# A change to a kernel

A Trainium2 kernel in raw Bass. Each change is traced through the code before it is run; then its result is given, and at the end why.

## The inputs

The reference program's inputs, by name, type and shape:

~~~text
x: float32 [128, 32, 256]
ctx_1024: float32 [128, 257, 256]
L0_xattn_Wq: float32 [256, 256]
L0_xattn_bq: float32 [256]
L0_xattn_Wk: float32 [256, 256]
L0_xattn_bk: float32 [256]
L0_xattn_Wv: float32 [256, 256]
L0_xattn_bv: float32 [256]
L0_xattn_Wo: float32 [256, 256]
L0_xattn_bo: float32 [256]
L0_attn_w_Q: float32 [256, 256]
L0_attn_w_K: float32 [256, 256]
L0_attn_w_V: float32 [256, 256]
L0_ffn_router_w: float32 [8, 256]
L0_ffn_w_gate: float32 [8, 512, 256]
L0_ffn_w_up: float32 [8, 512, 256]
L0_ffn_w_down: float32 [8, 256, 512]
L1_xattn_Wq: float32 [256, 256]
L1_xattn_Wo: float32 [256, 256]
L1_attn_W_qkv: float32 [256, 3072]
L1_attn_W_out: float32 [1024, 256]
L1_ffn_weight: float32 [256, 256]
~~~

## The kernel

This version passes the check below. Parts that the changes do not touch are left out, as marked.

~~~python
from contextlib import ExitStack
import numpy as np
import concourse.bass as bass
from concourse import mybir
F32 = mybir.dt.float32
F32R = mybir.dt.float32r
BF16 = mybir.dt.bfloat16
U32 = mybir.dt.uint32
I32 = mybir.dt.int32
ALU = mybir.AluOpType
ACT = mybir.ActivationFunctionType
AX_X = mybir.AxisListType.X
P = 128
B, T, D = 128, 32, 256
S = 257
# ... lines 16 to 19 left out
G = B * T // P
GPS = 4
# ... lines 22 to 27 left out
HG = 4
# ... lines 29 to 33 left out
CHUNK, ROUTE_STEPS = 16, 12
# ... lines 35 to 50 left out
    def at(self, *event):
        assert self.events[self.raised] == event, (self.name, self.events[self.raised], event)
        self.raised += 1
        return self.sem, self.by
class Engine:
    def __init__(self, do):
        self.do, self.seen = do, {}
    def wait_ge(self, count, *event):
        value = count.value[event]
        if self.seen.get(count.name, 0) < value:
            self.do.wait_ge(count.sem, value)
            self.seen[count.name] = value
class Ring:
    def __init__(self, tiles):
        self.tiles, self.n, self.emptied, self.holds = tiles, 0, [None] * len(tiles), {}
    def take(self, what, count, *event):
        slot = self.n % len(self.tiles)
        self.n += 1
        before, self.emptied[slot] = self.emptied[slot], (count, *event)
        self.holds[what] = self.tiles[slot]
        return self.tiles[slot], before
    def __getitem__(self, what):
        return self.holds[what]
class NormSignals:
    def __init__(self, count, name, tags):
        on_act = [t for t in tags if t in ("s0", "moe")]
        self.stats, self.aggr = (count(f"{name}_{n}", grid(tags, range(SG), range(GPS))) for n in ("stats", "aggr"))
        self.var, self.rstd, self.xn = (count(f"{name}_{n}", grid(tags, range(SG))) for n in ("var", "rstd", "xn"))
        self.mean, self.shift = (count(f"{name}_{n}", grid(on_act, range(SG))) for n in ("mean", "shift"))
        self.T = count(f"{name}_T", grid(tags, range(SG), range(KD)))
class Signals:
    def __init__(self, nc, stack):
# ... lines 83 to 92 left out
        for tag, names in (("x0", "kvqo"), ("s0", "qkv"), ("moe", ("router",)), ("x1", "qo"),
                           ("s1", ("qkv0", "qkv1", "qkv2", "out"))):
            for n in names:
                self.w_in[tag, n] = count(f"w_in_{tag}_{n}", [(i,) for i in range(pieces_of(tag, n))], 16)
        pieces = [(tag, n, i) for tag, n in self.w_in if n not in ("o", "router") and tag != "s0" for i in range(pieces_of(tag, n))]
# ... lines 98 to 116 left out
        self.t_xT, self.s_x0 = count("t_xT", grid(s, k)), count("s_x0", grid(g))
# ... lines 118 to 120 left out
        self.s_v = count("s_v", grid(("s1",), g, half))
# ... lines 122 to 128 left out
        self.plan = count("plan", [*grid(("scan",), range(6)), ("place",), ("tiles",), *grid(("ends",), range(4)), *grid((
            "all_places", "at_own", "slot", "tile_f", "tile", "row", "passed", "owner", "w_at", "over", "pair", "second",
# ... lines 131 to 141 left out
        self.r_qkv_ps = count("r_qkv_ps", [(n, i, c) for n in g for i, c in ((0, 0), (0, 1), (1, 0), (1, 1), (2, 0), (2, 1))])
# ... lines 143 to 147 left out
        self.bit_w_in, self.bit_w, self.bit_sum = count("bit_w_in", [()], 16), count("bit_w", grid(range(6))), count("bit_sum", [()])
# ... lines 149 to 177 left out
class Weight(Split):
    def __init__(self, nc, stack, s, tag, name, dram, stages):
        shape = list(dram.shape)
        super().__init__(nc, stack, f"w_{name}_{tag}", [P, int(np.prod(shape[1:]))])
# ... lines 182 to 184 left out
    def load(self, sp):
        for i, stage in enumerate(self.stages):
            sp.do.dma_start(stage[:, 0:self.columns], self.dram[:, i * self.columns:(i + 1) * self.columns]).then_inc(
                *self.s.w_in[self.tag, self.name].at(i))
    def split_hi(self, act):
        for i, stage in enumerate(self.stages):
            c = slice(i * self.columns, (i + 1) * self.columns)
            act.wait_ge(self.s.w_in[self.tag, self.name], len(self.stages) - 1)
            act.do.activation(self.hi[:, c], stage[:, 0:self.columns], ACT.Copy).then_inc(*self.s.w_hi.at(self.tag, self.name, i))
    def split_lo(self, dve):
        for i, stage in enumerate(self.stages):
            c = slice(i * self.columns, (i + 1) * self.columns)
            dve.wait_ge(self.s.w_in[self.tag, self.name], len(self.stages) - 1)
            dve.wait_ge(self.s.w_hi, self.tag, self.name, i)
            dve.do.tensor_tensor(self.lo[:, c], stage[:, 0:self.columns], self.hi[:, c].bitcast(F32), ALU.subtract).then_inc(
                *self.s.w_lo.at(self.tag, self.name, i))
# ... lines 201 to 206 left out
class LayerNorm:
    def __init__(self, nc, stack, s, tag, X, consts, dest, buffers=1, on_act=False):
        self.s, self.tag, self.X, self.consts, self.dest = s, tag, X, consts, dest
        self.c, self.on_act = s.norms[tag], on_act
        t = lambda n, shape: stack.enter_context(nc.sbuf_tensor(f"ln_{n}_{tag}", shape, F32))
# ... lines 212 to 219 left out
    def take_stats(self, dve, i, j):
        c, tag = self.c, self.tag
        dve.do.bn_stats(self.stats[:, j, :], self.X[:, GPS * i + j, :]).then_inc(*c.stats.at(tag, i, j))
        dve.wait_ge(c.stats, tag, i, j)
        dve.do.bn_aggr(self.mv[:, j, :], self.stats[:, j, :]).then_inc(*c.aggr.at(tag, i, j))
        if j == GPS - 1:
            dve.wait_ge(c.aggr, tag, i, j)
            if self.on_act and i:
                dve.wait_ge(c.shift, tag, i - 1)
            dve.do.tensor_scalar(self.var[:, :], self.mv[:, :, 1], LN_EPS, None, ALU.add).then_inc(*c.var.at(tag, i))
            if self.on_act:
                dve.do.tensor_scalar(self.minus_mean[:, :], self.mv[:, :, 0], -1.0, None, ALU.mult).then_inc(*c.mean.at(tag, i))
    def root(self, pool, i):
        c, tag = self.c, self.tag
        pool.wait_ge(c.var, tag, i)
        if self.on_act and i:
            pool.wait_ge(c.xn, tag, i - 1)
        pool.do.tensor_tensor(self.rstd[:, :], self.var[:, :], self.consts["minus_half"][:, :], ALU.pow).then_inc(*c.rstd.at(tag, i))
        if self.on_act:
            pool.wait_ge(c.rstd, tag, i)
            pool.wait_ge(c.mean, tag, i)
            pool.do.tensor_tensor(self.shift[:, :], self.minus_mean[:, :], self.rstd[:, :], ALU.mult).then_inc(*c.shift.at(tag, i))
    def scale(self, dve, i):
        c, tag = self.c, self.tag
        dve.wait_ge(c.rstd, tag, i)
        if i >= len(self.xn):
            dve.wait_ge(c.T, tag, i - len(self.xn), KD - 1)
        for j in range(GPS):
            ins = dve.do.tensor_scalar(self.rows(i)[:, j, :], self.X[:, GPS * i + j, :], self.mv[:, j, 0:1],
                                       self.rstd[:, j:j + 1], ALU.subtract, ALU.mult)
        ins.then_inc(*c.xn.at(tag, i))
    def scale_on_act(self, act, i):
        c, tag = self.c, self.tag
        act.wait_ge(c.shift, tag, i)
        if i >= len(self.xn):
            act.wait_ge(c.T, tag, i - len(self.xn), KD - 1)
        for j in range(GPS):
            ins = act.do.activation(self.rows(i)[:, j, :], self.X[:, GPS * i + j, :], ACT.Identity, bias=self.shift[:, j:j + 1],
                                    scale=self.rstd[:, j:j + 1])
        ins.then_inc(*c.xn.at(tag, i))
# ... lines 260 to 266 left out
    def turn(self, pe, i, k, ring):
        bank, emptied = ring.take(("xT", i, k), self.s.xT_lo, self.tag, i, k)
        self.turn_to(pe, i, k, bank, emptied)
    def at(self, t, i, k):
        return t[:, k, :] if t.shape[2] == GPS * P else t[:, k, i * GPS * P:(i + 1) * GPS * P]
# ... lines 272 to 284 left out
class CrossAttention:
    def __init__(self, nc, stack, s, tag, X, ctx, consts, mats, biases, first, share=None, y_out=None):
        self.s, self.tag, self.X, self.ctx, self.consts, self.biases, self.first = s, tag, X, ctx, consts, biases, first
        self.share, self.y_out = share, y_out
        def sb(name, shape, dt=F32):
            return stack.enter_context(nc.sbuf_tensor(f"{name}_{tag}", shape, dt))
        def split(name, shape):
            return Split(nc, stack, f"{name}_{tag}", shape)
        self.xT = split("xT", [P, KD, GPS * P])
        self.ln = LayerNorm(nc, stack, s, tag, X, consts, self.xT)
# ... lines 295 to 314 left out
        self.v_out = [nc.dram_tensor(f"v_out{i}_{tag}", (P, HG * SB * (XD + 1)), F32, kind="Internal").ap()
                      for i in range(4)] if self.v_is_k else None
        self.y_in = sb("y_in", [P, 2, GPS, D]) if y_out is not None else None
        self.ps = stack.enter_context(nc.psum_tensor(f"ps_score_{tag}", [P, HG, 512], F32))
        self.banks = Ring([stack.enter_context(nc.psum_tensor(f"ps_{i}_{tag}", [P, 512], F32)) for i in range(3)])
        self.ps_v = stack.enter_context(nc.psum_tensor(f"ps_v_{tag}", [P, 2, HG, XD + 1], F32))
    def sync(self, sp):
# ... lines 322 to 360 left out
        for n in self.of_ctx:
            self.w[n].load(sp)
        load_ctx(0)
        if self.first:
            load_constants, load_x = self.first
            load_constants(sp)
            self.w["q"].load(sp)
# ... lines 368 to 388 left out
    def tensor(self, pe):
        s, tag, w, banks = self.s, self.tag, self.w, self.banks
        def project_q(n, m):
            bank, emptied = banks.take(("q", n, m), s.q, tag, n, m, 1)
# ... lines 393 to 398 left out
        def project_k(b, m):
            bank, emptied = banks.take(("k", b, m), s.k, tag, b, m)
# ... lines 401 to 409 left out
        def project_v(b, j):
            bank, emptied = banks.take(("v", b, j), s.v, tag, b, j)
# ... lines 412 to 441 left out
        def turn_weighed(p):
            bank, emptied = banks.take(("weighed", p), s.attn, tag, p)
# ... lines 444 to 447 left out
        def project_out(a):
            out = [banks.take(("o", 2 * a + c), s.x_out, tag, 2 * a + c) for c in range(2)]
# ... lines 450 to 454 left out
            for r in range(HG):
                for c, (bank, _) in enumerate(out):
# ... lines 457 to 493 left out
    def scalar(self, act):
        s, tag, banks = self.s, self.tag, self.banks
        def q(n, m):
# ... lines 497 to 501 left out
            for x in range(2):
                act.do.activation(self.q[n % 2][:, m, :, x, :], banks["q", n, m][:, :].rearrange("p (s q) -> p s q", q=T),
                                  ACT.Identity, bias=self.bq[:, m, x:x + 1] if self.biases else 0.0,
                                  scale=self.consts["pair_scale"][:, x:x + 1]).then_inc(*s.q.at(tag, n, m, x))
# ... lines 506 to 532 left out
        for n in self.of_ctx:
            self.w[n].split_hi(act)
        for b in range(2):
            ctx_hi(b)
        for n in self.of_x:
            self.w[n].split_hi(act)
# ... lines 539 to 559 left out
    def vector(self, dve):
        s, tag, banks = self.s, self.tag, self.banks
        def find_max(b, half):
# ... lines 563 to 566 left out
            dve.do.tensor_reduce(self.neg_max[b % 2][:, r], self.ps[:, r, 0:S], AX_X, ALU.max, negate=True).then_inc(
# ... lines 568 to 599 left out
        def keep_attn(p):
# ... lines 601 to 605 left out
            if self.biases:
                dve.do.tensor_tensor(out, src, self.biases["v"][:, :].unsqueeze(2).to_broadcast([P, HG, T]), ALU.add).then_inc(
# ... lines 608 to 610 left out
        def add_out(g):
            dve.wait_ge(s.o_ps, tag, g // 2)
            dve.do.tensor_tensor(self.X[:, g, :], self.X[:, g, :], banks["o", g][:, 0:D], ALU.add).then_inc(*s.x_out.at(tag, g))
# ... lines 614 to 624 left out
        for n in self.of_ctx:
            self.w[n].split_lo(dve)
# ... lines 627 to 633 left out
        if self.y_in:
            dve.wait_ge(s.y_in, 0, 1)
            for n in range(2):
                for j in range(GPS):
                    ins = dve.do.scalar_tensor_tensor(out=self.X[:, j, :], in0=self.y_in[:, n, j, :], scalar=self.share[:, n, j:j + 1],
                                                      in1=self.X[:, j, :], op0=ALU.mult, op1=ALU.add)
                ins.then_inc(*s.y_first.at(n))
                dve.wait_ge(s.y_first, n)
        for j in range(GPS):
            self.ln.take_stats(dve, 0, j)
        for n in self.of_x:
            self.w[n].split_lo(dve)
        dve.wait_ge(s.pad, tag)
        turn_v(0)
        self.ln.scale(dve, 0)
# ... lines 649 to 653 left out
        for i in range(B + self.lag + 4):
            n, j = i // BPS + 1, i % BPS
            a, rest = divmod(i - self.lag - 10, BPS // 2)
            if not rest and a >= 0:
                add_out(2 * a)
                add_out(2 * a + 1)
# ... lines 660 to 675 left out
            if n < SG and j in (5, 6):
# ... lines 677 to 679 left out
                for half in range(GPS // 2):
                    self.ln.take_stats(dve, n, (j - 5) * (GPS // 2) + half)
            if n < SG and j == 7:
                self.ln.scale(dve, n)
    def gpsimd(self, pool):
# ... lines 685 to 693 left out
        def add_y(i, step):
# ... lines 695 to 700 left out
            else:
# ... lines 702 to 704 left out
                pool.do.tensor_tensor(self.X[:, g, :], self.X[:, g, :], y, ALU.add).then_inc(*(s.y_added if n else s.y_half).at(i))
# ... lines 706 to 711 left out
        self.ln.root(pool, 0)
        ctx_lo(2)
        for i in range(B + self.lag + 4):
# ... lines 715 to 717 left out
            if n < SG and j == 6:
                self.ln.root(pool, n)
# ... lines 720 to 724 left out
            if self.biases and not rest and a >= 0:
                for g in (2 * a, 2 * a + 1):
                    pool.wait_ge(s.x_out, tag, g)
                    pool.do.tensor_tensor(self.X[:, g, :], self.X[:, g, :], self.biases["o"][:, :], ALU.add).then_inc(
# ... lines 729 to 734 left out
class SelfSoftmax:
    def __init__(self, s, tag, order, tiles, score, scale, bound):
        self.s, self.tag, self.order, self.t, self.score, self.scale, self.bound = s, tag, order, tiles, score, scale, bound
# ... lines 738 to 741 left out
    def scores(self, pe, g, q_k):
        s, tag, R = self.s, self.tag, self.order.R
        if g:
            if self.bound is None:
# ... lines 746 to 753 left out
    def exponent(self, act, g):
        s, tag, e = self.s, self.tag, g % 2
        act.wait_ge(s.s_shift, tag, g)
        act.do.activation(self.t["prob"][e][:, :], self.t["shifted"][e][:, :], ACT.Exp,
                          scale=self.scale if self.bound is None else 1.0).then_inc(*s.s_exp.at(tag, g))
    def softmax(self, dve, g):
# ... lines 760 to 767 left out
        if self.bound is not None:
            for r in range(R):
                ins = dve.do.scalar_tensor_tensor(out=self.cell(t["shifted"][e][:, :])[:, r], in0=self.score[:, r], scalar=self.scale,
# ... lines 771 to 774 left out
        dve.do.tensor_reduce(self.stat(t["neg_max"][e][:, :]), src, AX_X, ALU.max, negate=True).then_inc(*s.s_max.at(tag, g))
        dve.wait_ge(s.s_max, tag, g)
        dve.do.tensor_tensor(self.cell(t["shifted"][e][:, :]), src,
                             self.stat(t["neg_max"][e][:, :]).unsqueeze(3).to_broadcast([P, R, NH, T]), ALU.add).then_inc(
# ... lines 779 to 783 left out
        dve.do.tensor_reduce(t["sums"][e][:, :], t["prob"][e][:, :].rearrange("p (h q) -> p h q", q=T), AX_X, ALU.add).then_inc(
# ... lines 785 to 790 left out
    def weigh(self, pe, g, out, v, dv):
        s, tag, probT = self.s, self.tag, self.t["probT"][g % 2]
        pe.wait_ge(s.s_probT, tag, g)
        for h in range(H):
            c0 = self.order.column[h]
            for b in range(BPG):
                rows = slice(b * T, (b + 1) * T)
                ins = pe.do.matmul(out[rows, h, :], probT[rows, c0:c0 + T], v[rows, h * dv:(h + 1) * dv], start=True, stop=True)
        ins.then_inc(*s.s_pv.at(tag, g))
# ... lines 800 to 809 left out
        at, self.free = self.free, self.free + -(-int(np.prod(shape[1:])) * 4 // 32) * 32
        assert self.free <= self.end
        return self.nc.alloc_sbuf_tensor_at(name, shape, F32, offset=at)
class SelfAttention0:
    def __init__(self, nc, stack, s, X, consts, mats, w):
# ... lines 815 to 817 left out
        self.ln = LayerNorm(nc, stack, s, "s0", X, consts, None, 2, on_act=True)
# ... lines 819 to 827 left out
        self.add = [sb(f"add{i}", [P, D]) for i in range(2)]
# ... lines 829 to 832 left out
    def load(self, sp):
        for n in "qkv":
            sp.do.dma_start(self.w[n][:, :, :], self.mats[n]).then_inc(*self.s.w_in["s0", n].at(0))
# ... lines 836 to 846 left out
    def turn(self, pe, i, k, banks):
        bank, emptied = banks.take(("xT", i, k), self.s.t_xT, i, k)
# ... lines 849 to 854 left out
    def project(self, pe, i, name, m, banks):
        bank, emptied = banks.take((name, i, m), self.s.t_kept[name], "s0", i, m)
# ... lines 857 to 863 left out
    def keep_q(self, act, i, m, banks):
# ... lines 865 to 868 left out
        for x in range(2):
            ins = act.do.activation(self.q[i % 2][:, m, :, x, :], banks["q", i, m][:, :].rearrange("p (n q) -> p n q", q=T), ACT.Copy,
                                    scale=self.consts["pair_scale"][:, x:x + 1])
# ... lines 872 to 900 left out
    def find_max(self, dve, g):
# ... lines 902 to 904 left out
        dve.do.tensor_reduce(self.neg_max[e][:, :, :], src, AX_X, ALU.max, negate=True).then_inc(*s.s_max.at("s0", g))
# ... lines 906 to 908 left out
        dve.do.tensor_tensor(self.shifted[e][:, :, :, :], src, self.neg_max[e][:, :, :].unsqueeze(3).to_broadcast([P, HG, BPG, T]),
                             ALU.add).then_inc(*s.s_shift.at("s0", g))
# ... lines 911 to 923 left out
    def weigh(self, pe, g):
        s, i = self.s, g // GPS
        pe.wait_ge(s.t_v_placed[i % 2], i, HG - 1)
        pe.wait_ge(s.s_probT, "s0", g)
        if g >= 2:
            pe.wait_ge(s.s_out, "s0", g - 2)
        out = self.weighed(g)
        for r in range(HG):
            for b in range(BPG):
                ins = pe.do.matmul(out[b * T:(b + 1) * T, r * HG:(r + 1) * HG, :], self.probT[g % 2][:, r, b, :],
                                   self.v_wide[i % 2][:, :, r, g % GPS * BPG + b, :], start=True, stop=True)
        ins.then_inc(*s.s_pv.at("s0", g))
    def normalise(self, dve, g):
        s, e, src = self.s, g % 2, self.weighed(g)
        dve.wait_ge(s.s_pv, "s0", g)
        dve.do.reciprocal(self.inv[e][:, :], src[:, :, XD]).then_inc(*s.s_inv.at("s0", g))
        if g >= 2:
            dve.wait_ge(s.s_x0, g - 2)
        dve.wait_ge(s.s_inv, "s0", g)
        dve.do.tensor_tensor(self.add[e][:, :].rearrange("p (h d) -> p h d", d=XD), src[:, :, 0:XD],
                             self.inv[e][:, :].unsqueeze(2).to_broadcast([P, H, XD]), ALU.mult).then_inc(*s.s_out.at("s0", g))
    def add_out(self, pool, g):
        pool.wait_ge(self.s.s_out, "s0", g)
        pool.do.tensor_tensor(self.X[:, g, :], self.X[:, g, :], self.add[g % 2][:, :], ALU.add).then_inc(*self.s.s_x0.at(g))
class Router:
    def __init__(self, nc, stack, s, X, consts, mats, kept, xn_out):
# ... lines 950 to 952 left out
        self.router = sb("router", [P, KD, E])
        self.ln = LayerNorm(nc, stack, s, "moe", X, consts, None, 2, on_act=True)
# ... lines 955 to 958 left out
    def load(self, sp):
        sp.do.dma_start(self.router[:, :, :], self.mats["router"]).then_inc(*self.s.w_in["moe", "router"].at(0))
# ... lines 961 to 964 left out
    def scale(self, act, i):
        if i >= 2:
            act.wait_ge(self.s.xn_left[i % 2], i - 2)
        self.ln.scale_on_act(act, i)
    def turn(self, pe, i, k, banks):
        bank, emptied = banks.take(("rows", i, k), self.s.m_xT, i, k)
# ... lines 971 to 976 left out
    def logits(self, pe, i, banks):
        s = self.s
        bank, emptied = banks.take(("logit", i), s.route, i, 1)
        pe.wait_ge(s.m_xT, i, KD - 1)
        pe.wait_ge(s.w_in["moe", "router"], 0)
        if emptied:
            pe.wait_ge(*emptied)
        for j in range(GPS):
            for k in range(KD):
                ins = pe.do.matmul(bank[:, j * E:(j + 1) * E], self.xT[i % 2][:, k, j * P:(j + 1) * P], self.router[:, k, :],
# ... lines 987 to 991 left out
    def shift(self, dve, i, banks):
# ... lines 993 to 995 left out
        dve.do.tensor_reduce(self.stat[:, 0, :], logit, AX_X, ALU.max, negate=True).then_inc(*s.route.at(i, 0))
        dve.wait_ge(s.route, i, 0)
        dve.do.tensor_tensor(self.logit[:, :, :], logit, self.stat[:, 0, :].unsqueeze(2).to_broadcast([P, GPS, E]), ALU.add).then_inc(
            *s.route.at(i, 1))
    def choose(self, dve, i):
        s, hot, both, share = self.s, self.kept.hot, self.kept.both, self.kept.share
# ... lines 1002 to 1004 left out
        dve.do.tensor_reduce(self.stat[:, 1, :], self.prob[:, :, :], AX_X, ALU.add).then_inc(*s.route.at(i, 2))
# ... lines 1006 to 1017 left out
        dve.do.tensor_tensor(self.stat[:, 2, :], self.top[:, :, 0], self.top[:, :, 1], ALU.add).then_inc(*s.route.at(i, 7))
# ... lines 1019 to 1031 left out
        dve.do.tensor_tensor(both[:, g, :], hot[:, 0, g, :], hot[:, 1, g, :], ALU.add).then_inc(*s.route.at(i, 11))
# ... lines 1033 to 1035 left out
        self.hot, self.both, self.share = keep("hot", [P, 2, G, E]), keep("both", [P, G, E]), keep("share", [P, 2, G])
class SelfAndRouter:
    def __init__(self, nc, stack, s, X, consts, mats, routed, w, xn_out):
        self.s, self.experts, self.w = s, mats["experts"], w
        self.self = SelfAttention0(nc, stack, s, X, consts, mats, w)
        self.router = Router(nc, stack, s, X, consts, mats, routed, xn_out)
        self.banks = Ring([stack.enter_context(nc.psum_tensor(f"ps_{i}_s0", [P, 512], F32)) for i in range(2)])
# ... lines 1043 to 1050 left out
    def sync(self, sp):
        a, router = self.self, self.router
        a.load(sp)
        router.load(sp)
        a.place_v(sp, 0)
        for g, now, j, after, rows, routed in self.steps():
            i = g // GPS
            if j == 3:
                if after is not None:
                    a.place_v(sp, after)
                if rows is not None:
                    router.leave_rows(sp, rows)
                if i < E_FIRST:
                    sp.do.dma_start(self.w.tile[:, i * W_EXPERT:(i + 1) * W_EXPERT], self.experts[i]).then_inc(*self.s.e_in.at(i))
        for i in range(2):
            sp.wait_ge(self.s.xn_left[i], SG - 2 + i)
    def tensor(self, pe):
        a, router, banks = self.self, self.router, self.banks
        for k in range(KD):
            a.turn(pe, 0, k, banks)
        for name in "qkv":
            for m in range(KD):
                a.project(pe, 0, name, m, banks)
# ... lines 1074 to 1079 stand in the diff
            if j == 0 and after is not None:
                for k in range(KD):
                    a.turn(pe, after, k, banks)
            if j == 1 and routed is not None:
                router.logits(pe, routed, banks)
# ... lines 1085 to 1102 stand in the diff
            if j == 0:
                if routed is not None:
                    for k in range(KD):
                        router.keep_turned(act, routed, k, banks)
                if after is not None:
                    for k in range(KD):
# ... lines 1109 to 1131 stand in the diff
            if j == 1 and routed is not None:
                router.shift(dve, routed, banks)
# ... lines 1134 to 1143 stand in the diff
                for m in range(KD):
# ... lines 1145 to 1163 stand in the diff
class Experts:
    def __init__(self, nc, stack, s, consts, mats, routed, w, xn_out, y_out):
        self.nc, self.s, self.consts, self.mats, self.hot, self.both = nc, s, consts, mats, routed.hot, routed.both
        self.xn_out, self.y_out = xn_out, y_out
        def sb(name, shape, dt=F32):
            return stack.enter_context(nc.sbuf_tensor(f"{name}_moe", shape, dt))
        def ps(name):
            return stack.enter_context(nc.psum_tensor(f"ps_{name}_moe", [P, 512], F32))
        self.w = w.tile
        self.scan = [sb(f"scan{i}", [P, 2 * G, E]) for i in range(2)]
        self.ends = [sb(f"ends{i}", [P, 2 * E]) for i in range(2)]
        self.place, self.at_own = sb("place", [P, G, E]), sb("at_own", [P, 2, G, E])
        self.slot, self.tile, self.tile_f, self.row = sb("slot", [P, 2 * G]), sb("tile", [P, 2 * G], BF16), sb("tile_f", [P, 2 * G]), sb("row", [P, 2 * G], BF16)
# ... lines 1177 to 1190 left out
        self.banks = Ring([ps(str(i)) for i in range(4)])
# ... lines 1192 to 1195 left out
    def tensor(self, pe):
        s, banks = self.s, self.banks
        def count():
            both = self.both[:, :, :].rearrange("p g e -> p (g e)")
            for what, table, taken in (("before", "below", (s.plan, "place")), ("all", "ones", (s.plan, "scan", 0))):
                bank, emptied = banks.take(what, *taken)
# ... lines 1202 to 1205 left out
        def code():
            bank, emptied = banks.take("coded", s.plan, "pair")
# ... lines 1208 to 1219 left out
        def turn_x(t):
            bank, emptied = banks.take(("x", t), s.x_inT, t)
# ... lines 1222 to 1236 left out
        def turn_hid(t):
            bank, emptied = banks.take(("hid", t), s.hidT, t)
# ... lines 1239 to 1244 left out
        def down(t, base):
            bank, emptied = banks.take(("y", t), s.y, t)
# ... lines 1247 to 1253 left out
        def expert_of(t):
            return self.nc.values_load(self.w_at[0:1, t:t + 1], engines=[mybir.EngineType.PE], min_val=0,
                                       max_val=(E - 1) * W_EXPERT, skip_runtime_bounds_check_because=
                                       "it is the number of experts whose tiles have all passed, at most E - 1, times W_EXPERT")
# ... lines 1258 to 1274 left out
    def scalar(self, act):
        s, banks = self.s, self.banks
# ... lines 1277 to 1282 left out
        for c in range(2 * G // CHUNK):
# ... lines 1284 to 1286 left out
            for j in range(CHUNK):
                ins = act.do.activation(self.coded[c % 2][:, j, 1, :], self.tile_hot[c % 2][:, j, :], ACT.Copy,
                                        scale=float(2 * G - c * CHUNK - j))
# ... lines 1290 to 1303 left out
    def vector(self, dve):
        s, banks = self.s, self.banks
        def prefix(tiles, size, shift, n, *name):
# ... lines 1307 to 1309 left out
            dve.do.tensor_tensor(at(out[0], now), at(out[1], now), at(out[1], moved), ALU.add).then_inc(*s.plan.at(*name))
            dve.wait_ge(s.plan, *name)
        def plan():
# ... lines 1313 to 1319 left out
            dve.do.tensor_tensor(self.place[:, :, :], banks["before"][:, 0:G * E].rearrange("p (g e) -> p g e", e=E),
                                 total[:, G - 1:2 * G - 1, :], ALU.add).then_inc(*s.plan.at("place"))
            dve.do.tensor_scalar(self.ends[1][:, E:], total[:, 2 * G - 1, :], 1.0 / P, (P / 2 - 0.5) / P, ALU.mult, ALU.add).then_inc(
                *s.plan.at("tiles"))
            dve.wait_ge(s.plan, "tiles")
            dve.do.tensor_scalar(self.ends[0][:, E:], self.ends[1][:, E:], ROUND, ROUND, ALU.add, ALU.subtract).then_inc(
# ... lines 1326 to 1330 left out
            dve.do.scalar_tensor_tensor(out=self.place[:, :, :], in0=ends[:, E - 1:2 * E - 1].unsqueeze(1).to_broadcast([P, G, E]),
                                        scalar=float(P), in1=self.place[:, :, :], op0=ALU.mult, op1=ALU.add).then_inc(
# ... lines 1333 to 1338 left out
            dve.do.tensor_reduce(self.slot[:, :], self.at_own[:, :, :, :].rearrange("p n g e -> p (n g) e"), AX_X, ALU.add).then_inc(
# ... lines 1340 to 1344 left out
            dve.do.tensor_scalar(self.tile[:, :], self.tile_f[:, :], ROUND, ROUND, ALU.add, ALU.subtract).then_inc(*s.plan.at("tile"))
            dve.wait_ge(s.plan, "tile")
            dve.do.scalar_tensor_tensor(out=self.row[:, :], in0=self.tile[:, :], scalar=-float(P), in1=self.slot[:, :], op0=ALU.mult,
                                        op1=ALU.add).then_inc(*s.plan.at("row"))
        def plan_experts():
# ... lines 1350 to 1353 left out
            dve.do.tensor_reduce(self.owner[:, :], self.passed[:, :, :], AX_X, ALU.add).then_inc(*s.plan.at("owner"))
# ... lines 1355 to 1357 left out
        def code(c):
# ... lines 1359 to 1365 left out
            dve.do.tensor_tensor(self.row_hot[c % 2][:, :, :], self.numbers[:, :].unsqueeze(1).to_broadcast(rows),
                                 self.row[:, n].unsqueeze(2).to_broadcast(rows), ALU.is_equal).then_inc(*s.row_hot.at(c))
# ... lines 1368 to 1370 left out
        def decode():
            code = banks["coded"]
            dve.wait_ge(s.decoded, 2 * G // CHUNK - 1)
            dve.do.tensor_scalar(self.over[:, :], code[:, N_TILES:2 * N_TILES], -float(P), float(2 * B * T + P - 1), ALU.mult,
                                 ALU.add).then_inc(*s.plan.at("over"))
# ... lines 1376 to 1381 left out
            dve.do.tensor_tensor(self.from_token[:, :], self.pair[:, :], self.over[:, :], ALU.add).then_inc(*s.plan.at("from_token"))
# ... lines 1383 to 1394 left out
        dve.wait_ge(s.plan, "row")
# ... lines 1396 to 1432 left out
class BitLinear:
    def __init__(self, nc, stack, s, X, consts, weight, banks, out):
        self.s, self.X, self.consts, self.weight, self.banks, self.out = s, X, consts, weight, banks, out
        def sb(name, shape, dt=F32):
            return stack.enter_context(nc.sbuf_tensor(f"{name}_bit", shape, dt))
        self.w32 = sb("w32", [P, KD * D])
        self.row = sb("row", [P, 1])
        self.wscale, self.inv_scale = sb("scale", [P, 1]), sb("inv_scale", [P, 1])
        self.wq = sb("wq", [P, KD * D], BF16)
        self.stats, self.mv = sb("stats", [P, G, 6]), sb("mv", [P, G, 2])
        self.var, self.rstd, self.top, self.inv, self.back = (sb(n, [P, G]) for n in ("var", "rstd", "top", "inv", "back"))
        self.xn = [sb(f"xn{i}", [P, GPS, D]) for i in range(2)]
        self.zT = [sb(f"zT{i}", [P, D], BF16) for i in range(3)]
    def load(self, sp):
        sp.do.dma_start(self.w32[:, :], self.weight.rearrange("p a b -> p (a b)")).then_inc(*self.s.bit_w_in.at())
    def store(self, sp, i):
        sp.wait_ge(self.s.bit_x, i * GPS + GPS - 1)
        sp.do.dma_start(self.out[:, i * GPS:(i + 1) * GPS, :], self.X[:, i * GPS:(i + 1) * GPS, :]).then_inc(*self.s.stored.at(i))
    def sum_weight(self, pe):
# ... lines 1452 to 1461 stand in the diff
        dve.wait_ge(s.bit_w, 1)
        dve.do.reciprocal(self.inv_scale[:, :], self.wscale[:, :]).then_inc(*s.bit_w.at(2))
        dve.wait_ge(s.bit_w, 2)
        dve.do.tensor_scalar(w32[:, :], w32[:, :], self.inv_scale[:, 0:1], ROUND, ALU.mult, ALU.add).then_inc(*s.bit_w.at(3))
        dve.wait_ge(s.bit_w, 3)
        dve.do.tensor_scalar(w32[:, :], w32[:, :], ROUND, 1.0, ALU.subtract, ALU.min).then_inc(*s.bit_w.at(4))
        dve.wait_ge(s.bit_w, 4)
        dve.do.tensor_scalar(self.wq[:, :], w32[:, :], -1.0, None, ALU.max).then_inc(*s.bit_w.at(5))
    def take_stats(self, dve, g):
        s = self.s
        dve.wait_ge(s.s_x1, g)
        dve.do.bn_stats(self.stats[:, g, :], self.X[:, g, :]).then_inc(*s.bit_stats.at(g))
        dve.wait_ge(s.bit_stats, g)
        dve.do.bn_aggr(self.mv[:, g, :], self.stats[:, g, :]).then_inc(*s.bit_aggr.at(g))
        if g % GPS == GPS - 1:
            sg = slice(g - GPS + 1, g + 1)
            dve.wait_ge(s.bit_aggr, g)
            dve.do.tensor_scalar(self.var[:, sg], self.mv[:, sg, 1], LN_EPS, None, ALU.add).then_inc(*s.bit_var.at(g // GPS))
    def root(self, pool, i):
        sg = slice(i * GPS, (i + 1) * GPS)
        pool.wait_ge(self.s.bit_var, i)
        pool.do.tensor_tensor(self.rstd[:, sg], self.var[:, sg], self.consts["minus_half"][:, :], ALU.pow).then_inc(
            *self.s.bit_rstd.at(i))
    def quantise(self, dve, i):
# ... lines 1486 to 1494 left out
        dve.do.tensor_reduce(self.top[:, sg], xn[:, :, :], AX_X, ALU.max, apply_absolute_value=True).then_inc(*s.bit_top.at(i))
        dve.wait_ge(s.bit_top, i)
        dve.do.tensor_scalar(self.top[:, sg], self.top[:, sg], 1e-8, None, ALU.add).then_inc(*s.bit_a.at(i))
# ... lines 1498 to 1501 left out
    def round_z(self, dve, i):
# ... lines 1503 to 1511 left out
        dve.do.tensor_scalar(xn[:, :, :], xn[:, :, :], ROUND, ROUND, ALU.add, ALU.subtract).then_inc(*s.bit_z.at(i))
    def turn(self, pe, g):
        bank, emptied = self.banks.take(("z", g), self.s.bit_zT, g)
# ... lines 1515 to 1526 left out
    def product(self, pe, g):
        bank, emptied = self.banks.take(("bit_y", g), self.s.bit_x, g)
        pe.wait_ge(self.s.bit_zT, g)
        pe.wait_ge(self.s.bit_w, 5)
# ... lines 1531 to 1536 left out
    def add(self, dve, g):
        dve.wait_ge(self.s.bit_y_ps, g)
        dve.wait_ge(self.s.bit_back, g // GPS)
        dve.do.scalar_tensor_tensor(out=self.X[:, g, :], in0=self.banks["bit_y", g][:, 0:D], scalar=self.back[:, g:g + 1],
                                    in1=self.X[:, g, :], op0=ALU.mult, op1=ALU.add).then_inc(*self.s.bit_x.at(g))
class SelfAttention1:
    def __init__(self, nc, stack, s, X, consts, mats, out):
        self.s, self.X, self.consts = s, X, consts
        tag = self.tag = "s1"
        def sb(name, shape, dt=F32):
            return stack.enter_context(nc.sbuf_tensor(f"{name}_{tag}", shape, dt))
        self.xT = [Split(nc, stack, f"xT{i}_{tag}", [P, KD, GPS * P]) for i in range(2)]
        self.ln = LayerNorm(nc, stack, s, tag, X, consts, None)
# ... lines 1550 to 1562 left out
        self.banks = Ring([stack.enter_context(nc.psum_tensor(f"ps_{i}_{tag}", [P, 512], F32)) for i in range(4)])
# ... lines 1564 to 1566 left out
        self.bit = BitLinear(nc, stack, s, X, consts, mats["bit"], self.banks, out)
        flat = lambda a: a[:, :, :].rearrange("p a b -> p (a b)")
        self.wqkv = [Weight(nc, stack, s, tag, f"qkv{i}", mats["qkv"][i], m)
                     for i, m in enumerate(([flat(a) for a in self.qT], [flat(a) for a in self.kT], self.v))]
        self.wout = Weight(nc, stack, s, tag, "out", mats["out"], [flat(a) for a in self.bit.xn])
    def turns(self, g, i, c):
        return (g * 4 + i * 2 + c) % 2
    def turn_before(self, g, i, c):
        n = g * 4 + i * 2 + c - 2
        return (n // 4, n // 2 % 2, n % 2) if n >= 0 else None
    def steps(self):
        for g in range(G + 2 + 2 * GPS):
# ... lines 1579 to 1587 stand in the diff
    def tensor(self, pe):
        s, tag, banks, ident = self.s, self.tag, self.banks, self.consts["ident"]
        def project(g, i, c):
            n, j = g // GPS, g % GPS
            if i == 2:
                bank, emptied = banks.take(("qkv", g, i, c), s.s_v, tag, g, c)
            else:
                bank, emptied = banks.take(("qkv", g, i, c), s.r_swap, g, i, c)
            self.ln.await_turned(pe, n)
            if emptied:
                pe.wait_ge(*emptied)
            self.wqkv[i].await_split(pe)
            split_product(pe, bank[:, :], lambda k: self.xT[n % 2].pair(lambda a: a[:, k, j * P:(j + 1) * P]),
                          lambda k: self.wqkv[i].part(k, c * 512, (c + 1) * 512), KD).then_inc(*s.r_qkv_ps.at(g, i, c))
        def turn(g, i, c):
            bank, emptied = banks.take(("rot", g, i, c), s.r_qkT, g, i, c)
# ... lines 1604 to 1613 left out
        def turn_out(g, c):
            bank, emptied = banks.take(("attn", g, c), s.a_lo, g, c)
            pe.wait_ge(s.s_out, tag, g)
            if emptied:
                pe.wait_ge(*emptied)
            for n in range(4):
                ins = pe.do.transpose(bank[:, n * P:(n + 1) * P], self.attn[:, c * 512 + n * P:c * 512 + (n + 1) * P], ident[:, :])
            ins.then_inc(*s.a_T.at(g, c))
        def project_out(g):
            bank, emptied = banks.take(("o", g), s.s_x1, g)
            pe.wait_ge(s.a_hi, g, self.NB - 1)
            pe.wait_ge(s.a_lo, g, self.NB - 1)
            if emptied:
                pe.wait_ge(*emptied)
# ... lines 1628 to 1637 stand in the diff
            if out:
                turn_out(g - 2, 0)
            if now:
                project(g, 1, 0)
                project(g, 1, 1)
            if out:
                turn_out(g - 2, 1)
            if now:
                turn(g, 0, 0)
                turn(g, 0, 1)
            if before:
                pe.wait_ge(s.r_qkT, g - 1, 1, self.NB - 1)
# ... lines 1650 to 1661 left out
            if 0 <= last < G:
                self.bit.turn(pe, last)
            if before:
# ... lines 1665 to 1667 left out
                self.soft.weigh(pe, g - 1, self.out, self.v[(g - 1) % 2], D1)
            if 0 <= last < G:
                self.bit.product(pe, last)
    def scalar(self, act):
        s, tag, banks = self.s, self.tag, self.banks
# ... lines 1673 to 1681 left out
            act.do.activation(self.v[g % 2][:, c * 512:(c + 1) * 512], banks["qkv", g, 2, c][:, :], ACT.Copy).then_inc(
                *s.s_v.at(tag, g, c))
        def keep_turned(g, i, c):
            act.wait_ge(s.r_T, g, i, c)
            if g >= 2:
                act.wait_ge(s.s_score, tag, g - 2)
            act.do.activation((self.qT, self.kT)[i][g % 2][:, 4 * c:4 * c + 4, :],
                              banks["rot", g, i, c][:, :].rearrange("p (n q) -> p n q", q=P), ACT.Copy).then_inc(*s.r_qkT.at(g, i, c))
        def attn_hi(g, c):
            act.wait_ge(s.a_T, g, c)
            if g:
                act.wait_ge(s.a_o_ps, g - 1)
# ... lines 1694 to 1702 stand in the diff
            if now:
                keep_turned(g, 0, 0)
                keep_turned(g, 0, 1)
            if before:
                self.soft.exponent(act, g - 1)
            if now:
                keep_v(g, 0)
                keep_turned(g, 1, 0)
            if n < SG and j == 3:
                prepare(n)
            if now:
                keep_turned(g, 1, 1)
                keep_v(g, 1)
            if 0 <= last < G:
                self.bit.keep_turned(act, last)
    def vector(self, dve):
        s, tag, banks = self.s, self.tag, self.banks
# ... lines 1720 to 1730 left out
                dve.wait_ge(s.r_rot, *old)
            dve.do.tensor_tensor(self.turned[e][:, :, :], b3, cos, ALU.mult).then_inc(*s.r_turned.at(g, i, c))
            for a in range(2):
                sin = self.consts["sin"][:, a::2].unsqueeze(1).to_broadcast([P, self.HB, D1 // 2])
                ins = dve.do.tensor_tensor(self.swapped[e][:, :, a::2], b3[:, :, 1 - a::2], sin, ALU.mult)
            ins.then_inc(*s.r_swap.at(g, i, c))
        def attn_lo(g, c):
            dve.wait_ge(s.a_T, g, c)
            if g:
                dve.wait_ge(s.a_o_ps, g - 1)
            dve.wait_ge(s.a_hi, g, c)
# ... lines 1742 to 1759 stand in the diff
                rotate(g, 1, 0)
                rotate(g, 1, 1)
            if out:
                attn_lo(g - 2, 1)
            if before:
                self.soft.softmax(dve, g - 1)
            if out:
                dve.wait_ge(s.a_o_ps, g - 2)
                dve.do.tensor_tensor(self.X[:, g - 2, :], self.X[:, g - 2, :], banks["o", g - 2][:, 0:D], ALU.add).then_inc(
                    *s.s_x1.at(g - 2))
            if n < SG and j == 3:
                prepare(n)
            if n < SG and j == 1:
                for i in range(GPS):
                    self.ln.take_stats(dve, n, i)
            if n < SG and j == 2:
                self.ln.scale(dve, n)
            if 0 <= g - 3 < G:
                self.bit.take_stats(dve, g - 3)
            if 0 <= done < SG:
                if jd == 1:
                    self.bit.quantise(dve, done)
                if jd == 2:
                    self.bit.round_z(dve, done)
# ... lines 1784 to 1791 left out
            if 0 <= last < G:
                self.bit.add(dve, last)
    def gpsimd(self, pool):
        s = self.s
        def rotate(g, i, c):
# ... lines 1797 to 1801 left out
            pool.do.tensor_tensor(self.rot[e][:, :, :], self.turned[e][:, :, :], self.swapped[e][:, :, :], ALU.add).then_inc(
                *s.r_rot.at(g, i, c))
        self.ln.root(pool, 0)
        for g, now, before, out, n, j, done, jd, last in self.steps():
# ... lines 1806 to 1809 left out
            if n < SG and j == 1:
                self.ln.root(pool, n)
            if 0 <= g - 3 < G and (g - 3) % GPS == GPS - 1:
                self.bit.root(pool, (g - 3) // GPS)
def build(nc, a, out):
    with ExitStack() as stack:
# ... lines 1816 to 1818 left out
        X = sb("X", [P, G, D])
# ... lines 1820 to 1825 left out
        pe, dve, act, pool, sp = Engine(nc.tensor), Engine(nc.vector), Engine(nc.scalar), Engine(nc.gpsimd), Engine(nc.sync)
# ... lines 1827 to 1834 left out
        def run(stage):
            with nc.Block() as block:
                @block.tensor
                def _(eng):
# ... lines 1839 to 1841 left out
                def _(eng):
# ... lines 1843 to 1845 left out
                def _(eng):
# ... lines 1847 to 1849 left out
                def _(eng):
# ... lines 1851 to 1853 left out
                def _(eng):
# ... lines 1855 to 1859 left out
        with ExitStack() as both:
            w = ExpertWeights(nc, both)
            with ExitStack() as own:
                mats = {**{n: a["s0_" + n] for n in "qkv"}, "router": a["moe_router"], "experts": a["moe_experts"]}
# ... lines 1864 to 1869 left out
        with ExitStack() as own:
            run(SelfAttention1(nc, own, s, X, consts, {"qkv": a["s1_qkv"], "out": a["s1_out"], "bit": a["bit_weight"]}, out))
def tables():
    rows = np.arange(P)
# ... lines 1874 to 1894 left out
def lay_out(i):
# ... lines 1896 to 1899 left out
    piece, row = np.arange(KD)[:, None], np.arange(P)[None, :]
    qk = columns(8 * piece + 2 * (row // T) + row // XD % 2, row % XD)
    self_qk = columns(4 * (row // T) + 2 * piece + row // XD % 2, row % XD)
    self_v = columns(4 * (2 * piece + row % T // XD) + row // T, row % XD)
    v = columns(8 * (row // 64) + 2 * (2 * piece + row % T // XD) + row // T % 2, row % XD)
    r, row = np.arange(HG)[None, :], np.arange(P)[:, None]
    group = row % 64 // XD
    o = columns(8 * (group // 2) + 2 * r + group % 2, row % XD)
# ... lines 1908 to 1934 left out
    rows = r.results[0]["out"].transpose(1, 0, 2).reshape(B, T, D)
    return rows[np.argsort(BATCHES)]
~~~

## The check

Each version is built for the chip and then run in the instruction-level simulator with its race detector on. The run must end, and the outputs must be finite and agree with the reference within bounds. A version can fail by a data race, a semaphore race, a deadlock, NaN or inf, wrong values, a read of memory that it has not written, or a refusal by the build. The simulator fills memory that was never written with NaN and refuses most reads of bytes that still belong to an earlier tile. The race detector takes semaphore waits and drains, with what follows from them, as order. Queue order serves between TensorE's matmuls and transposes, except in the row-tile case below; on another engine it does not order a compute instruction's write after an earlier compute instruction's read, whatever the distance. It also counts as data races, when nothing orders them, two engines on one PSUM bank and 32-partition quadrant, reads included; two matmuls from different row tiles of one tiling mode into one bank and quadrant; and two Pool instructions in which different Q7 cores both read or both write the same 16 partitions, the cores being counted from each operand's start partition. A wait on an engine's compute instruction covers its earlier compute instructions. Most reads of SBUF or PSUM bytes last written under another tensor's name are refused, padding included.

## Change 1, to the kernel above

~~~diff
--- before.py
+++ after.py
@@ -1074,6 +1074,8 @@
         for g, now, j, after, rows, routed in self.steps():
             if now is not None:
                 a.scores(pe, g)
+            if g == G:
+                a.weigh(pe, G - 1)
             if j == 0 and routed is not None:
                 for k in range(KD):
                     router.turn(pe, routed, k, banks)
@@ -1085,18 +1087,18 @@
             if j >= 1 and after is not None:
                 for m in range(KD):
                     a.project(pe, after, "qkv"[j - 1], m, banks)
-            if 1 <= g <= G:
+            if 1 <= g < G:
                 a.weigh(pe, g - 1)
     def scalar(self, act):
         a, router, banks = self.self, self.router, self.banks
         a.ln.scale_on_act(act, 0)
         for k in range(KD):
             a.keep_turned(act, 0, k, banks)
+        a.ln.scale_on_act(act, 1)
         for m in range(KD):
             a.keep_q(act, 0, m, banks)
         for m in range(KD):
             a.keep_k(act, 0, m, banks)
-        a.ln.scale_on_act(act, 1)
         for g, now, j, after, rows, routed in self.steps():
             if now is not None:
                 a.exponent(act, g)
@@ -1109,23 +1111,28 @@
                         a.keep_turned(act, after, k, banks)
             if j == 1 and routed is not None:
                 router.exponent(act, routed)
+            if g == G + 1:
+                router.scale(act, rows)
             if j in (1, 2) and after is not None:
                 for m in range(KD):
                     (a.keep_q, a.keep_k)[j - 1](act, after, m, banks)
             if j == 2 and after is not None and after + 1 < SG:
                 a.ln.scale_on_act(act, after + 1)
-            if j == 3 and rows is not None:
+            if j == 3 and g < G and rows is not None:
                 router.scale(act, rows)
     def vector(self, dve):
         a, router, banks = self.self, self.router, self.banks
-        for j in range(GPS):
-            a.ln.take_stats(dve, 0, j)
+        def take_rows(i):
+            dve.wait_ge(self.s.s_x0, i * GPS + GPS - 1)
+            for n in range(GPS):
+                router.ln.take_stats(dve, i, n)
+        for i in range(2):
+            for j in range(GPS):
+                a.ln.take_stats(dve, i, j)
         for t in a.v:
             ins = dve.do.memset(t[:, :, :, XD:XD + 1], 1.0)
         for m in range(KD):
             a.turn_v(dve, 0, m, banks)
-        for j in range(GPS):
-            a.ln.take_stats(dve, 1, j)
         for g, now, j, after, rows, routed in self.steps():
             if now is not None:
                 a.find_max(dve, g)
@@ -1134,10 +1141,8 @@
             if j == 1 and after is not None and after + 1 < SG:
                 for n in range(GPS):
                     a.ln.take_stats(dve, after + 1, n)
-            if j == 2 and rows is not None:
-                dve.wait_ge(self.s.s_x0, rows * GPS + GPS - 1)
-                for n in range(GPS):
-                    router.ln.take_stats(dve, rows, n)
+            if j == 2 and g < G and rows is not None:
+                take_rows(rows)
             if j == 2 and routed is not None:
                 router.choose(dve, routed)
             if j == 3 and after is not None:
@@ -1145,19 +1150,24 @@
                     a.turn_v(dve, after, m, banks)
             if now is not None:
                 a.turn_prob(dve, g)
-            if 2 <= g < G + 2:
+            if 2 <= g <= G:
                 a.normalise(dve, g - 2)
+            if g == G:
+                a.normalise(dve, G - 1)
+                take_rows(rows)
     def gpsimd(self, pool):
         a, router = self.self, self.router
-        a.ln.root(pool, 0)
+        for i in range(2):
+            a.ln.root(pool, i)
         for t in a.v_wide:
             ins = pool.do.memset(t[:, :, :, :, :], 0.0)
         ins.then_inc(*self.s.v_zero.at("s0"))
-        a.ln.root(pool, 1)
         for g, now, j, after, rows, routed in self.steps():
-            if 2 <= g < G + 2:
+            if 2 <= g <= G:
                 a.add_out(pool, g - 2)
-            if j == 2 and rows is not None:
+            if g == G:
+                a.add_out(pool, G - 1)
+            if rows is not None and j == (2 if g < G else 0):
                 router.ln.root(pool, rows)
             if j == 1 and after is not None and after + 1 < SG:
                 a.ln.root(pool, after + 1)
@@ -1452,10 +1462,11 @@
         bank, _ = self.banks.take("bit_w", self.s.bit_w, 1)
         pe.wait_ge(self.s.bit_w, 0)
         pe.do.matmul(bank[:, 0:1], self.consts["ones"][:, :], self.row[:, :], start=True, stop=True).then_inc(*self.s.bit_sum.at())
+    def sum_rows(self, dve):
+        dve.wait_ge(self.s.bit_w_in)
+        dve.do.tensor_reduce(self.row[:, :], self.w32[:, :], AX_X, ALU.add, apply_absolute_value=True).then_inc(*self.s.bit_w.at(0))
     def quantise_weight(self, dve):
         s, w32 = self.s, self.w32
-        dve.wait_ge(s.bit_w_in)
-        dve.do.tensor_reduce(self.row[:, :], w32[:, :], AX_X, ALU.add, apply_absolute_value=True).then_inc(*s.bit_w.at(0))
         dve.wait_ge(s.bit_sum)
         dve.do.tensor_scalar(self.wscale[:, :], self.banks["bit_w"][:, 0:1], 1.0 / (D * D), 1e-8, ALU.mult, ALU.add).then_inc(
             *s.bit_w.at(1))
@@ -1579,9 +1590,9 @@
             done, j = divmod(g - GPS - 2, GPS)
             yield g, g < G, 1 <= g <= G, 2 <= g < G + 2, g // GPS + 1, g % GPS, done, j, g - GPS - 5
     def sync(self, sp):
-        self.bit.load(sp)
         for w in (*self.wqkv, self.wout):
             w.load(sp)
+        self.bit.load(sp)
         for i in range(SG):
             self.bit.store(sp, i)
         sp.wait_ge(self.s.stored, SG - 1)
@@ -1628,10 +1639,11 @@
             self.wout.await_split(pe)
             split_product(pe, bank[:, 0:D], lambda k: self.attnT.pair(lambda a: a[:, k * P:(k + 1) * P]),
                           lambda k: self.wout.part(k, 0, D), F1 // P).then_inc(*s.a_o_ps.at(g))
-        self.bit.sum_weight(pe)
         for k in range(KD):
             self.ln.turn(pe, 0, k, banks)
         for g, now, before, out, n, j, done, jd, last in self.steps():
+            if g == 2:
+                self.bit.sum_weight(pe)
             if now:
                 project(g, 0, 0)
                 project(g, 0, 1)
@@ -1694,9 +1706,11 @@
             act.do.activation(self.attnT.hi[:, c * 512:(c + 1) * 512], banks["attn", g, c][:, :], ACT.Copy).then_inc(*s.a_hi.at(g, c))
         self.wqkv[0].split_hi(act)
         prepare(0)
-        for w in (*self.wqkv[1:], self.wout):
+        for w in self.wqkv[1:]:
             w.split_hi(act)
         for g, now, before, out, n, j, done, jd, last in self.steps():
+            if g == 1:
+                self.wout.split_hi(act)
             if out:
                 attn_hi(g - 2, 0)
                 attn_hi(g - 2, 1)
@@ -1742,18 +1756,23 @@
             at = slice(c * 512, (c + 1) * 512)
             dve.do.tensor_tensor(self.attnT.lo[:, at], banks["attn", g, c][:, :], self.attnT.hi[:, at].bitcast(F32),
                                  ALU.subtract).then_inc(*s.a_lo.at(g, c))
-        self.bit.quantise_weight(dve)
         for j in range(GPS):
             self.ln.take_stats(dve, 0, j)
         self.ln.scale(dve, 0)
         self.wqkv[0].split_lo(dve)
         prepare(0)
-        for w in (*self.wqkv[1:], self.wout):
-            w.split_lo(dve)
+        self.wqkv[1].split_lo(dve)
         for g, now, before, out, n, j, done, jd, last in self.steps():
+            if g == 1:
+                self.wout.split_lo(dve)
+                self.bit.sum_rows(dve)
+            if g == 2:
+                self.bit.quantise_weight(dve)
             if now:
                 rotate(g, 0, 0)
                 rotate(g, 0, 1)
+            if g == 0:
+                self.wqkv[2].split_lo(dve)
             if out:
                 attn_lo(g - 2, 0)
             if now:
~~~

### Trace

1. The diff, hunk by hunk.
 - Stage s0, `tensor`: `weigh(G-1)` moves from the end of g=32 to its start, touching `weighed(31)`, `s_pv` and `s_probT`.
 - Stage s0, `scalar`: `scale_on_act(1)` moves ahead of `keep_q`; the last `router.scale` moves to g=33.
 - Stage s0, `vector`: statistics for group 1 come first; `normalise(31)` and the last `take_rows` move to g=32.
 - Stage s0, `gpsimd`: `root(1)` moves ahead of the `v_wide` memset; `add_out(31)` and the last root move to g=32.
 - `BitLinear`: `sum_rows` is split out of `quantise_weight`.
 - Stage s1, `sync`: `bit.load` comes after the weights.
 - Stage s1, `tensor`: `sum_weight` moves from first of all to the start of g=2, which alters every slot number in the `banks` ring.
 - Stage s1, `scalar`/`vector`: the `wout` splits move to g=1, `wqkv[2].split_lo` into g=0, `sum_rows` to g=1 and `quantise_weight` to g=2.

2. Stage s0 start: can `take_stats(1, j)` overwrite what group 0 still needs? DVE issues var(0) and mean(0), both reading `mv`. It then issues `bn_stats(1,0)`, waits for `stats(1,0)`, and only then writes `mv[:,0]` with `bn_aggr`. A wait on an engine's compute instruction covers its earlier compute instructions, so both reads are over. `var` and `minus_mean` are rewritten behind `dve.wait_ge(c.shift, tag, i - 1)`, which follows Pool's reads of them. Nothing is lost.

3. Is there a cycle? Pool `root(1)` waits for xn(0), which ACT gives in `scale_on_act(0)` from shift(0). DVE var(1) needs shift(0), from Pool `root(0)`. ACT `scale_on_act(1)` needs shift(1). The chain is root(0), shift(0), {xn(0), var(1)}, root(1), shift(1), and never turns back. ACT's two `xn` buffers need no T wait for i=1. The `v_zero` increment only comes later.

4. Stage s0 tail, G=32. PE at g=32 runs `weigh(31)`: it waits for `s_probT` 31 (DVE, `turn_prob` at g=31) and `s_out` 29 (DVE, g=31). DVE at g=32 runs `normalise(30)`, then `normalise(31)`, which waits for `s_pv` 31 and `s_x0` 29 (Pool, g=31). Pool at g=32 adds 30, then 31, so `s_x0` keeps its event order. DVE `take_rows(rows)` then waits for `s_x0` through index 31, which closes if rows is 7. The body of `steps()` is left out; j=2 at g=34 had to deliver the same last group, and a row value constant over four steps is consistent with this.

5. Last router group: DVE var(7) waits for shift(6), issued by Pool at g=30. Pool `root(7)` waits for xn(6), from ACT at g=31. ACT `router.scale` at g=33 waits for shift(7), T(5) and `xn_left[1]` at 5, all of earlier steps. Queue positions show no loop.

6. Stage s1 weight splits: event order. `w_hi` is raised qkv0, qkv1, qkv2, out; `w_lo` likewise (before the loop, before the loop, g=0, g=1). Both match the `w_in` order from which `pieces` is built, so the assert in `at` holds.

7. Are the stage buffers still intact? qkv2 stages lie in `self.v`. ACT writes v[0] after `r_qkv_ps(0,2,c)`, and PE's `project(0,2,c)` calls `await_split` on qkv2, whose lo part DVE has then finished. `kT` is written only after `r_T(0,1,c)`, downstream of the qkv1 split. `wout` stages are `bit.xn`, written by `quantise` much later on the DVE that did the split, well past PE's first use of wout. DVE's two rotations before `wqkv[2].split_lo` need only qkv0, so PE does not stall for ever.

8. Does `sum_rows` plus `quantise_weight` order `w32`? The reduce reads w32 and raises bit_w 0; PE waits for it and raises bit_sum; DVE waits for bit_sum before rewriting w32. The bit_w order 0 to 5 stands.

9. Which bank does `sum_weight` take now? Its line is `bank, _ = self.banks.take("bit_w", self.s.bit_w, 1)`: the second value, the release of the previous holder, is dropped. Formerly it was the first take, n=0, where that value was None. Now count takes, four slots, KD=2:
 - `ln.turn(0,k)`: n=0,1.
 - g=0: six projects and four turns, n=2..11.
 - g=1: n=12..21. The printed order gives project(1,0,0/1) n=12,13; project(1,1,0/1) n=14,15; turn(1,0,0/1) n=16,17; the four left are n=18..21. Group 1 is prepared at j=3, not here, and `turn_out` needs g>=2.
 - g=2: "bit_w" n=22, slot 2.
 The previous holder of slot 2 is n=18, which is project(1,2,0) or turn(1,1,0); lines 1650 to 1661 hide which. Both are emptied by ACT: `keep_v(1,0)` raising `s_v`, or `keep_turned(1,1,0)` raising `r_qkT`.

10. Does some other PE wait cover that ACT read? The only wait in `sum_weight` is `pe.wait_ge(self.s.bit_w, 0)`. DVE raises it at the start of its g=1, before `rotate(1,0,0)`, so it says nothing of what ACT does in g=1 after the `wout` split. The latest ring waits of g=1 are n=21's, on the release of n=17, r_qkT(1,0,1); ACT does `keep_turned(1,0,1)` before `exponent(0)` and `keep_v(1,0)`. `weigh(0)` waits for `s_probT` 0, which goes back through DVE softmax(0) to ACT `exponent(0)`, still before `keep_v(1,0)`. The turns of (1,1,c) wait for Pool's rotation, fed by DVE and PE. Lines 1665 to 1667 are hidden, but serve g-1=0.

11. Consequence: PE may run `matmul(bank[:, 0:1], ...)` with start=True in slot 2 while ACT is reading all 512 columns of that bank, or before it does. All quadrants overlap. The Trainium skill (PSUM page) states that a TensorE write and a ScalarE read in the same bank and quadrant at once are a collision, and that nothing in the chip arbitrates. Column 0 would also be overwritten before its read. The take also replaces the old release in `emptied[2]`, and project(2,0,0), at n=23, waits for slot 3's holder.

12. Others after the finding: DVE's read of the bank waits for bit_sum, and the next user of slot 2 waits for bit_w 1. There is no deadlock at g=2, since DVE reaches `quantise_weight` after softmax(0), and PE's weigh(0) needs nothing later from DVE. Moving `bit.load` uses its own semaphore `bit_w_in`.

13. Weighing: the s0 moves close. The one fault is the dropped release of slot 2, an unordered PE write against an ACT read of one PSUM bank. Wrong values could follow, but the missing order is met first. The forecast is a data race; the residual doubt is an unseen PE wait in lines 1650 to 1667.

Verdict before the run: it fails with a data race (chance of passing: 6 in 100).

### Result

The version failed with a data race.

~~~text
PsumBankConflict: PSUM bank conflict (core 0): PE WRITE(ps_2_s1) and the earlier Activation READ(ps_2_s1) both use PSUM bank 6, partitions 0-31, and nothing orders them: the earlier instruction is Activation instruction #2373 and engine PE is only synchronized with Activation instructions through #2372.
Prior Instruction I-48598 : ACT Activation wait:S[r_qkv_ps]>=11 out=[dt.float32@v1_s1_set:[[1024, 128], [1, 512]]] in=[dt.float32@ps_2_s1_set:[[512, 128], [1, 512]], 0, 1, 0] func=ActivationFunctionType.Copy  update:S[s_v]++1
Current Instruction I-40509 :  PE Matmult wait:S[bit_w]>=1 out=[dt.float32@ps_2_s1_set:[[512, 128], [1, 1]]] in=[dt.float32@row_bit_set:[[1, 128], [1, 1]], dt.float32@constants_set+290:[[679, 128], [1, 128]]] start_tensor_calc=True stop_tensor_calc=True tile_size=(128, 128) tile_position=(0, 0)  update:S[bit_sum]++1
~~~

## Why change 1 failed

Another version passed the same check. Against the failing version:

~~~diff
--- before.py
+++ after.py
@@ -1459,8 +1459,10 @@
         sp.wait_ge(self.s.bit_x, i * GPS + GPS - 1)
         sp.do.dma_start(self.out[:, i * GPS:(i + 1) * GPS, :], self.X[:, i * GPS:(i + 1) * GPS, :]).then_inc(*self.s.stored.at(i))
     def sum_weight(self, pe):
-        bank, _ = self.banks.take("bit_w", self.s.bit_w, 1)
+        bank, emptied = self.banks.take("bit_w", self.s.bit_w, 1)
         pe.wait_ge(self.s.bit_w, 0)
+        if emptied:
+            pe.wait_ge(*emptied)
         pe.do.matmul(bank[:, 0:1], self.consts["ones"][:, :], self.row[:, :], start=True, stop=True).then_inc(*self.s.bit_sum.at())
     def sum_rows(self, dve):
         dve.wait_ge(self.s.bit_w_in)
~~~

`sum_weight` takes a bank with `bank, _ = self.banks.take("bit_w", self.s.bit_w, 1)` and throws away the release of its previous holder. In the passing kernel this was the ring's first take, where that release was `None`. The change moves it to g=2. Two takes for the first turns, ten in g=0 and ten in g=1 come first, so it is take 22, and 22 % 4 = 2: `ps_2_s1`.

The message names the previous holder. In `r_qkv_ps`, g=0 gives values 1 to 6, so 11 is (1, 2, 0). The ACT copy into `v1_s1` is therefore `keep_v(1, 0)`, reading take 18. `sum_weight` waits only for `bit_w` 0, raised by DVE at the start of its g=1. PE is ordered with ACT through #2372, and the copy is #2373.

The rule is in the check and the PSUM page of the Trainium skill: two engines on one bank and quadrant need an order. The repair keeps `emptied` and adds `pe.wait_ge(*emptied)` before the matmul, here on `s_v` of (1, 0). That is a real cure.

A chip would be exposed too. The PSUM page says the hardware does not arbitrate and that colliding reads mostly get wrong data. A matmul that lands first would also replace column 0 before it is copied into `v`. Not run on a chip.

The trace in hindsight. The forecast was right. One side remark is false: step 1 says that moving `sum_weight` alters every slot number in the `banks` ring. Only the takes ahead of its new place shift by one; project(2,0,0) is take 23 before and after the change, and the later takes keep their slots too. Step 9 counts afresh, so the forecast does not rest on it. Step 9 decided it, with take 22 on slot 2 and the dropped release. Step 10 showed that the known PE waits reach ACT only up to `exponent(0)`, which agrees with the message's limit just before the copy.

Step 9 left open whether take 18 was project(1,2,0) or turn(1,1,0), as those lines are left out. The wait for `r_qkv_ps` 11 settles it as project(1,2,0). The doubt in step 13 about an unseen PE wait is settled as well: none covers the copy.

Step 4 rested on a guess that rows is 7 at g=32, since the body of `steps()` is left out. The passing version keeps that code and passes.

To carry over. When a bank take that was first in its ring is moved behind other takes, recount its slot and check that it waits for the previous holder's release. A discarded release is harmless only while the slot has had no holder, or where another wait already covers that release.
